# A change to a kernel

A Trainium2 kernel in raw Bass for eight cores. Each change is traced through the code before it is run; then its result is given, and at the end why.

## The inputs

From the reference program:

~~~python
kernel_name = 'mk_seq_postln_d1_jaxref_1024_14341f'
def setup_inputs(seed: int = 0):
    np.random.seed(seed)
    _w = jnp.asarray
    def _L0_attn_setup():
        import jax, jax.numpy as jnp
        import numpy as np
        B, S, H = (2, 8192, 1024)
        NUM_HEADS = 16
        HEAD_DIM = H // NUM_HEADS
        KERNEL = 7
        DILATION = 1
        SCALE = 1.0 / np.sqrt(HEAD_DIM)
        key = jax.random.key(seed)
        ks = jax.random.split(key, 9)
        init = 0.02
        return {'hidden_states': jax.random.normal(ks[0], (B, S, H), dtype=jnp.float32), 'w_q': jax.random.normal(ks[1], (H, H), dtype=jnp.float32) * init, 'b_q': jnp.zeros((H,), dtype=jnp.float32), 'w_k': jax.random.normal(ks[2], (H, H), dtype=jnp.float32) * init, 'b_k': jnp.zeros((H,), dtype=jnp.float32), 'w_v': jax.random.normal(ks[3], (H, H), dtype=jnp.float32) * init, 'b_v': jnp.zeros((H,), dtype=jnp.float32), 'w_o': jax.random.normal(ks[4], (H, H), dtype=jnp.float32) * init, 'b_o': jnp.zeros((H,), dtype=jnp.float32)}
    _L0_attn_in = _L0_attn_setup()
    def _L0_ffn_setup():
        import jax, jax.numpy as jnp
        import numpy as np
        B, T, C, E, K = (4, 4096, 1024, 8, 2)
        H = 4 * C
        key = jax.random.key(seed)
        ks = jax.random.split(key, 7)
        s = 0.02
        return {'x': jax.random.normal(ks[0], (B, T, C), jnp.float32), 'gate_w': jax.random.normal(ks[1], (C, E), jnp.float32) * s, 'gate_b': jnp.zeros((E,), jnp.float32), 'w1': jax.random.normal(ks[2], (E, C, H), jnp.float32) * s, 'b1': jnp.zeros((E, H), jnp.float32), 'w2': jax.random.normal(ks[3], (E, H, C), jnp.float32) * s, 'b2': jnp.zeros((E, C), jnp.float32)}
    _L0_ffn_in = _L0_ffn_setup()
    _d = {
        "L0_attn_hidden_states": _L0_attn_in["hidden_states"],
        "L0_attn_w_q": _L0_attn_in["w_q"],
        "L0_attn_b_q": _L0_attn_in["b_q"],
        "L0_attn_w_k": _L0_attn_in["w_k"],
        "L0_attn_b_k": _L0_attn_in["b_k"],
        "L0_attn_w_v": _L0_attn_in["w_v"],
        "L0_attn_b_v": _L0_attn_in["b_v"],
        "L0_attn_w_o": _L0_attn_in["w_o"],
        "L0_attn_b_o": _L0_attn_in["b_o"],
        "L0_ffn_gate_w": _L0_ffn_in["gate_w"],
        "L0_ffn_gate_b": _L0_ffn_in["gate_b"],
        "L0_ffn_w1": _L0_ffn_in["w1"],
        "L0_ffn_b1": _L0_ffn_in["b1"],
        "L0_ffn_w2": _L0_ffn_in["w2"],
        "L0_ffn_b2": _L0_ffn_in["b2"],
    }
    _x0 = _d["L0_attn_hidden_states"]
    _d["L0_attn_hidden_states"] = jax.random.normal(jax.random.fold_in(jax.random.key(seed), 1), (2, 8192, 1024), dtype=_x0.dtype)
    del _x0
    return _d
~~~

## The kernel

This version passes the check below. Parts that the changes do not touch are left out, as marked.

~~~python
import numpy as np
from contextlib import ExitStack
import concourse.bass as bass
import concourse.mybir as mybir
from concourse.bass_utils import run_bass_kernel_spmd
from concourse.alu_op_type import AluOpType
F32 = mybir.dt.float32
BF16 = mybir.dt.bfloat16
I32 = mybir.dt.int32
AF = mybir.ActivationFunctionType
AX = mybir.AxisListType
SEQ = 8192
D = 1024
CORE_T = 2048
NE = 8
HF = 4096
NG = 4
GCOLS = 1024
NEG = -1.0e30
BQ = 58
NBLK = 36
NSTEP = NBLK // 2
CHUNKS = ((0, 8), (8, 16), (16, 24), (24, 32), (32, 36))
WC = 470
OTR = 512
ENGS = ("pe", "act", "dve", "pool", "sp")
_DEC = {"pe": "tensor", "act": "scalar", "dve": "vector", "pool": "gpsimd", "sp": "sync"}
CAP = 576
ROWS = 2048
XROWS = NE * ROWS
XW = D + 16
ZW = 780
DMA_SEMS = ("sSET", "sSETp", "sXB0", "sXB1", "sXB2", "sXB3", "sWQA", "sWQB", "sWKA", "sWKB",
            "sWV", "sWO", "sXR0", "sXR1", "sXR2", "sXR3", "sZ",
            "sX1S0", "sX1S1", "sX1S2", "sX1S3", "sSC0", "sSC1", "sSC2", "sSC3", "sSC4", "sSC5", "sSC6", "sSC7",
            "sW1_0", "sW1_1", "sW1_2", "sW1_3", "sW2_0", "sW2_1", "sW2_2", "sW2_3",
            "sXG", "sB2", "sYS0", "sYS1", "sYS2", "sYS3", "sYS4", "sG0", "sG1", "sG2", "sG3", "sG4",
            "sRC", "sXL0", "sXL1", "sGA0", "sGA1", "sGB0", "sGB1",
            "sO0", "sO1")
class Prog:
    def __init__(self, nc, stack):
        self.nc = nc
        names = list(DMA_SEMS) + ["sPE", "sACT", "sDVE", "sPL"]
        self.h = {n: stack.enter_context(nc.semaphore(n)) for n in names}
        self.v = {n: 0 for n in names}
        self.q = {e: [] for e in ENGS}
        self.waited = {e: {n: 0 for n in names} for e in ENGS}
        self.floor = {n: 0 for n in names}
    def op(self, eng, fn, waits=(), inc=None, k=1):
        ev = None
        if inc is not None:
            self.v[inc] += k
            ev = (inc, self.v[inc])
        ws = tuple(w for w in waits if w is not None)
        self.q[eng].append((fn, ws, inc, k))
        return ev
    def last(self):
        return [(n, self.v[n]) for n in ("sPE", "sACT", "sDVE", "sPL")]
    def run(self):
        q = self.q
        self.q = {e: [] for e in ENGS}
        nc = self.nc
        for eng, engobj in (("pe", nc.tensor), ("act", nc.scalar), ("dve", nc.vector), ("pool", nc.gpsimd),
                            ("sp", nc.sync)):
            self.emit(eng, engobj, q[eng])
    def barrier(self):
        self.nc.all_engine_barrier()
        for n in self.v:
            if n not in DMA_SEMS:
                self.floor[n] = self.v[n]
    def emit(self, eng, engobj, ops):
        for fn, waits, incname, k in ops:
            for (sn, val) in waits:
                if val <= self.floor[sn]:
                    continue
                if self.waited[eng][sn] >= val:
                    continue
                engobj.wait_ge(self.h[sn], val)
                self.waited[eng][sn] = val
            inst = fn(engobj)
            if incname is not None:
                inst.then_inc(self.h[incname], k)
    def flush(self, name):
        q = self.q
        self.q = {e: [] for e in ENGS}
        with self.nc.Block(name) as blk:
            for eng in ENGS:
                ops = q[eng]
                if not ops:
                    continue
                def body(engobj, ops=ops, eng=eng):
                    self.emit(eng, engobj, ops)
                getattr(blk, _DEC[eng])(body)
        for n in self.v:
            if n not in DMA_SEMS:
                self.floor[n] = self.v[n]
def emit_experts(nc, p, S2, v, w1_ev):
    w1_d, w2_d, b2_d, xg_d, out_d = v["w1_d"], v["w2_d"], v["b2_d"], v["xg_d"], v["out_d"]
    id_bf, b1pc, eps = v["id_bf"], v["b1pc"], v["eps"]
    HC = CAP // 2
    sb2 = lambda n, s, d: S2.enter_context(nc.sbuf_tensor("m_" + n, s, d))
    ps2 = lambda n, s, d: S2.enter_context(nc.psum_tensor("m_" + n, s, d))
    TT = CAP // 128
    REM = CAP - TT * 128
    w1b = v["wA"]
    w2b = [sb2("w2b%d" % i, [128, 8 * D], BF16) for i in range(NG)]
    hT = sb2("hT", [128, 32 * CAP], BF16)
    xgs = sb2("xgs", [128, TT * D + 512], BF16)
    xgT = sb2("xgT", [128, 8 * CAP], BF16)
    zb = [sb2("z%d" % i, [128, D if i < TT else 512], F32) for i in range(TT + 1)]
    b2f = sb2("b2f", [128, D], F32)
    rec = sb2("rec", [128, (TT + 1) * 8], F32)
    dec = [sb2("dec%d" % i, [128, (TT + 1) * 3], F32) for i in range(2)]
    rix = [sb2("rix%d" % i, [128, TT + 1], I32) for i in range(2)]
    dtm = sb2("dtm", [128, (TT + 1) * 4], F32)
    fst = sb2("fst", [128, (TT + 1) * 20], F32)
    pH = [ps2("pH%d" % i, [128, 1024], F32) for i in range(2)]
    pY = [ps2("pY%d" % i, [128, 1024], F32) for i in range(2)]
    done = v["done"]
    def col(e_i, i, t, r0=0, r1=128):
        return dec[e_i % 2][r0:r1, i * (TT + 1) + t: i * (TT + 1) + t + 1]
    w2_ev, h_ev, relu_ev, y_ev, xg_ev, xt_ev, b2_ev, tr_ev, rec_ev, dec_ev = ({} for _ in range(10))
    g_ev, mix_ev, z_ev, ms_ev, ap_ev, st_ev = ({} for _ in range(6))
    limits = {}
    def limit(e, n):
        if n not in limits:
            limits[n] = e.to_reg(n)
        return limits[n]
    def load_w1(e_i, g):
        w1_ev[(e_i, g)] = p.op(
            "pool",
            lambda e: e.dma_start(
                w1b[g][:].rearrange("p (c n) -> p c n", c=8),
                w1_d.ap()[e_i, :, g * GCOLS:(g + 1) * GCOLS].rearrange("(c p) n -> p c n", p=128)),
            waits=[h_ev.get((e_i - 1, g * 8 + 7))] + ([xg_ev[0]] if e_i == 0 else []), inc="sW1_%d" % g, k=16)
    def load_w2(e_i, g):
        w2_ev[(e_i, g)] = p.op(
            "pool",
            lambda e: e.dma_start(
                w2b[g][:].rearrange("p (c n) -> p c n", c=8),
                w2_d.ap()[e_i, g * GCOLS:(g + 1) * GCOLS, :].rearrange("(c p) n -> p c n", p=128)),
            waits=[y_ev.get((e_i - 1, TT, g))] + (done if e_i == 0 else []), inc="sW2_%d" % g, k=16)
    def load_xg(e_i):
        p.op("sp",
             lambda e: e.dma_start(
                 xgs[:, 0:TT * D].bitcast(I32).rearrange("p (t n) -> p t n", t=TT),
                 xg_d.ap()[e_i * ROWS: e_i * ROWS + TT * 128, 0:D // 2].rearrange("(t p) n -> p t n", p=128)),
             waits=[tr_ev.get((e_i - 1, TT))] + (done if e_i == 0 else []), inc="sXG", k=16)
        for h in range(2):
            xg_ev[e_i] = p.op(
                "sp",
                lambda e, h=h: e.dma_start(
                    xgs[h * 64: h * 64 + REM, TT * D: TT * D + 512].bitcast(I32),
                    xg_d.ap()[e_i * ROWS + TT * 128: e_i * ROWS + CAP, h * 256: h * 256 + 256]),
                waits=(), inc="sXG", k=16)
    def load_rec(e_i):
        rb = rec[:].bitcast(I32)
        p.op("sp",
             lambda e: e.dma_start(
                 rb[:, 0:TT * 8].rearrange("p (t n) -> p t n", t=TT),
                 xg_d.ap()[e_i * ROWS: e_i * ROWS + TT * 128, D // 2:XW // 2].rearrange("(t p) n -> p t n", p=128)),
             waits=[dec_ev.get(e_i - 1)] + (done if e_i == 0 else []), inc="sRC", k=16)
        for h in range(2):
            rec_ev[e_i] = p.op(
                "sp",
                lambda e, h=h: e.dma_start(
                    rb[h * 64: h * 64 + REM, TT * 8: TT * 8 + 8],
                    xg_d.ap()[e_i * ROWS + TT * 128: e_i * ROWS + CAP, D // 2:XW // 2]),
                waits=(), inc="sRC", k=16)
    def decode(e_i):
# ... lines 171 to 174 left out
        ix = rix[e_i % 2]
        dv = lambda fn, waits: p.op("dve", fn, waits=waits, inc="sDVE")
        old = [ap_ev.get((e_i - 2, TT)), st_ev.get((e_i - 2, TT))] + (done if e_i == 0 else [])
        em = dv(lambda e: e.tensor_single_scalar(m, code, float(NE - e_i), AluOpType.is_equal),
# ... lines 179 to 190 left out
    def load_b2(e_i):
        b2_ev[e_i] = p.op("sp", lambda e: e.dma_start(b2f[:], b2_d.ap()[e_i:e_i + 1, :].to_broadcast([128, D])),
                          waits=[mix_ev.get((e_i - 1, i)) for i in (TT, TT - 1)] + (done if e_i == 0 else []), inc="sB2", k=16)
    def index(e_i, t):
        ix = rix[e_i % 2][:, t: t + 1]
        if t < TT:
            return out_d.ap(), ix, CORE_T - 1
        return out_d.ap().rearrange("r (h n) -> (r h) n", h=2), ix, 2 * CORE_T - 1
    def fetch(e_i, t):
        src, ix, top = index(e_i, t)
        g_ev[(e_i, t)] = p.op(
            "pool", lambda e: e.indirect_dma_start(
                zb[t][:], None, src, bass.IndirectOffsetOnAxis(ix, 0), bounds_check=limit(e, top), oob_is_err=False),
            waits=[dec_ev[e_i], zero_ev] + [st_ev.get((e_i - 1, i)) for i in range(TT + 1)], inc="sG%d" % t, k=16)
    def store(e_i, t):
        dst, ix, top = index(e_i, t)
        st_ev[(e_i, t)] = p.op(
            "pool", lambda e: e.indirect_dma_start(
                dst, bass.IndirectOffsetOnAxis(ix, 0), zb[t][:], None, bounds_check=limit(e, top), oob_is_err=False),
            waits=[ap_ev[(e_i, t)]], inc="sYS%d" % t, k=16)
    def mix(e_i, t):
        z = zb[t]
        parts = [(0, 128, 0, D)] if t < TT else [(h * 64, h * 64 + 64, h * 512, h * 512 + 512) for h in range(2)]
        for r0, r1, c0, c1 in parts:
            w = col(e_i, 0, t, r0, r1)
            mix_ev[(e_i, t)] = p.op(
                "dve", lambda e, w=w, r0=r0, r1=r1, c0=c0, c1=c1: e.scalar_tensor_tensor(
                    z[r0:r1, 0:c1 - c0], b2f[r0:r1, c0:c1], w, z[r0:r1, 0:c1 - c0], AluOpType.mult, AluOpType.add),
                waits=[g_ev[(e_i, t)], b2_ev[e_i]], inc="sDVE")
    def add_y(e_i, t):
        z, pb, n = zb[t], pY[t % 2], D if t < TT else 512
        c = lambda i, k=1, r0=0, r1=128: fst[r0:r1, t * 20 + i: t * 20 + i + k]
        w, s = col(e_i, 0, t), col(e_i, 1, t)
        dv = lambda fn, waits: p.op("dve", fn, waits=waits, inc="sDVE")
        a = z_ev[(e_i, t)] = dv(lambda e: e.scalar_tensor_tensor(z[:], pb[:, 0:n], w, z[:], AluOpType.mult, AluOpType.add),
                                [y_ev[(e_i, t, NG - 1)], mix_ev[(e_i, t)]])
        for q in range(n // 512):
            b = dv(lambda e, q=q: e.bn_stats(c(6 * q, 6), z[:, q * 512: q * 512 + 512]),
                   [a, ap_ev.get((e_i - 1, t))])
        m = dv(lambda e: e.bn_aggr(c(12, 2), c(0, 6 * (n // 512))), [b])
        if t < TT:
            ms_ev[(e_i, t)] = dv(lambda e: e.scalar_tensor_tensor(
                c(16), c(12), -1.0, s, AluOpType.mult, AluOpType.mult), [m])
        else:
            x1 = dv(lambda e: e.tensor_copy(c(6, 2, 0, 64), c(12, 2, 64, 128)), [m])
            x2 = dv(lambda e: e.tensor_copy(c(6, 2, 64, 128), c(12, 2, 0, 64)), [m])
            s2 = dv(lambda e: e.tensor_add(c(8, 2), c(12, 2), c(6, 2)), [x1, x2])
            d1 = dv(lambda e: e.tensor_sub(c(10), c(12), c(6)), [x1, x2])
            d2 = dv(lambda e: e.scalar_tensor_tensor(c(11), c(10), 0.5, c(10), AluOpType.mult, AluOpType.mult), [d1])
            dv(lambda e: e.tensor_add(c(13), c(9), c(11)), [s2, d2])
            ms_ev[(e_i, t)] = dv(lambda e: e.scalar_tensor_tensor(
                c(16), c(8), -0.5, s, AluOpType.mult, AluOpType.mult), [s2])
    def finish(e_i, t):
        z = zb[t]
        c = lambda i: fst[:, t * 20 + i: t * 20 + i + 1]
        s, o = col(e_i, 1, t), col(e_i, 2, t)
        ac = lambda fn, waits: p.op("act", fn, waits=waits, inc="sACT")
        l = ac(lambda e: e.activation(c(14), c(13), AF.Ln, scale=1.0 if t < TT else 0.5, bias=eps), [ms_ev[(e_i, t)]])
        r = ac(lambda e: e.activation(c(14), c(14), AF.Exp, scale=-0.5), [l])
        k = ac(lambda e: e.activation(c(15), c(14), AF.Identity, scale=s, bias=o), [r])
        b = ac(lambda e: e.activation(c(17), c(16), AF.Identity, scale=c(15)), [k])
        ap_ev[(e_i, t)] = ac(lambda e: e.activation(z[:], z[:], AF.Identity, scale=c(15), bias=c(17)), [b])
    def gather_T(e_i, tt):
        rows = 128 if tt < TT else REM
        bank = pH[tt % 2][:].bitcast(BF16)
        wt = [xg_ev[e_i], xt_ev.get((e_i, tt - 2))] + (done if e_i == 0 else [])
        if tt < 2:
            wt += [relu_ev.get((e_i - 1, 30 + tt)), h_ev.get((e_i - 1, 31))]
        for c in range(8):
            if tt < TT:
                src, idn, o = xgs[:, tt * D + c * 128: tt * D + c * 128 + 128], id_bf[:], c * 128
            else:
                h = c // 4
                src = xgs[h * 64: h * 64 + 64, TT * D + (c % 4) * 128: TT * D + (c % 4) * 128 + 128]
                idn = id_bf[h * 64: h * 64 + 64, h * 64: h * 64 + 64]
                o = h * D + (c % 4) * 128
            last = p.op(
                "pe",
                lambda e, src=src, idn=idn, o=o: e.transpose(bank[:, o: o + rows], src, idn),
                waits=wt if c == 0 else (), inc="sPE" if c == 7 else None)
        tr_ev[(e_i, tt)] = last
        dst = xgT[:].rearrange("p (c n) -> p c n", c=8)[:, :, tt * 128: tt * 128 + rows]
        if tt < TT:
            got = bank[:, 0:D].rearrange("p (c n) -> p c n", c=8)
        else:
            dst = dst.rearrange("p (h c) n -> p h c n", h=2)
            got = bank.rearrange("p (h c n) -> p h c n", h=2, c=8)[:, :, 0:4, 0:rows]
        xt_ev[(e_i, tt)] = p.op(
            "dve", lambda e: e.tensor_copy(dst, got),
            waits=[last, h_ev.get((e_i - 1, 31))], inc="sDVE")
    def up(e_i, j):
        g, b = j // 8, j % 2
        wm = [w1_ev[(e_i, g)]]
        if j >= 2:
            wm.append(relu_ev[(e_i, j - 2)])
        else:
            wm += [xt_ev[(e_i, tt)] for tt in range(TT + 1)]
        for k in range(8):
            for n in range(2):
                last = p.op(
                    "pe",
                    lambda e, k=k, n=n: e.matmul(
                        pH[b][:, n * 512: n * 512 + HC],
                        w1b[g][:, k * GCOLS + (j % 8) * 128: k * GCOLS + (j % 8) * 128 + 128],
                        xgT[:, k * CAP + n * HC: k * CAP + n * HC + HC],
                        start=(k == 0), stop=(k == 7)),
                    waits=wm if (k == 0 and n == 0) else (),
                    inc="sPE" if (k == 7 and n == 1) else None)
        h_ev[(e_i, j)] = last
        relu_ev[(e_i, j)] = p.op(
            "act",
            lambda e: e.activation(
                hT[:, j * CAP:(j + 1) * CAP].rearrange("p (n c) -> p n c", n=2),
                pH[b][:].rearrange("p (n c) -> p n c", n=2)[:, :, 0:HC],
                AF.Relu, bias=b1pc[:, e_i * 32 + j: e_i * 32 + j + 1], scale=1.0),
            waits=[last, y_ev.get((e_i - 1, TT, NG - 1))], inc="sACT")
    def down(e_i, t):
        pb = t % 2
        wm = [relu_ev[(e_i, 31)],
              z_ev.get((e_i, t - 2)) if t >= 2 else z_ev.get((e_i - 1, TT if t == 0 else TT - 1))]
        for j in range(32):
            g = j // 8
            w = (wm if j == 0 else []) + ([w2_ev[(e_i, g)]] if j % 8 == 0 else [])
            for fs in range(2):
                if t < TT:
                    out = pY[pb][:, fs * 512: fs * 512 + 512]
                    lhs = hT[:, j * CAP + t * 128: j * CAP + t * 128 + 128]
                else:
                    out = pY[pb][fs * 64: fs * 64 + REM, 0:512]
                    lhs = hT[:, j * CAP + t * 128: j * CAP + t * 128 + REM]
                last = p.op(
                    "pe",
                    lambda e, out=out, lhs=lhs, fs=fs, j=j, g=g: e.matmul(
                        out, lhs,
                        w2b[g][:, (j % 8) * D + fs * 512: (j % 8) * D + fs * 512 + 512],
                        start=(j == 0), stop=(j == 31)),
                    waits=w if fs == 0 else (),
                    inc="sPE" if (fs == 1 and j % 8 == 7) else None)
            if j % 8 == 7:
                y_ev[(e_i, t, g)] = last
    load_xg(0)
    load_rec(0)
    load_b2(0)
    for tt in range(TT + 1):
        gather_T(0, tt)
    for g in range(NG):
        if (0, g) not in w1_ev:
            load_w1(0, g)
    for z in zb:
        zero_ev = p.op("dve", lambda e, z=z: e.memset(z[:], 0.0), inc="sDVE")
    decode(0)
    load_w2(0, 0)
    for e_i in range(NE):
        nxt = e_i + 1 < NE
        if nxt:
            load_xg(e_i + 1)
            load_rec(e_i + 1)
        for j in range(32):
            up(e_i, j)
            if j == 3:
                if e_i > 0:
                    finish(e_i - 1, TT)
                    store(e_i - 1, TT)
                load_w2(e_i, 1)
                for t in range(TT + 1):
                    fetch(e_i, t)
                load_w2(e_i, 2)
                load_w2(e_i, 3)
            if nxt and j % 8 == 7:
                load_w1(e_i + 1, j // 8)
# ... lines 361 to 364 left out
        for t in range(TT):
            down(e_i, t)
            add_y(e_i, t)
            finish(e_i, t)
            store(e_i, t)
            if nxt:
                gather_T(e_i + 1, t)
                if t == 1:
                    decode(e_i + 1)
        if nxt:
            gather_T(e_i + 1, TT)
        down(e_i, TT)
        add_y(e_i, TT)
        if nxt:
            load_w2(e_i + 1, 0)
    finish(NE - 1, TT)
    store(NE - 1, TT)
    p.op("pool", lambda e: e.nop(), waits=[("sYS%d" % i, p.v["sYS%d" % i]) for i in range(TT + 1)])
    p.run()
    p.barrier()
def emit_combine(nc, p, x1_d, yd_d, out_d, slot, cw, scr, consts, name):
    with ExitStack() as S3:
        sb3 = lambda n, s, d: S3.enter_context(nc.sbuf_tensor(name + "_" + n, s, d))
        NB = 4
        xl = [sb3("x%d" % i, [128, D], F32) for i in range(NB)]
# ... lines 390 to 395 left out
        def fetch(t):
            b, par = t % NB, t % 2
            w = [ap_ev.get(t - NB), r2_ev.get(t - NB)]
            xl_ev[t] = p.op("sp", lambda e: e.dma_start(xl[b][:], x1_d.ap()[t * 128: t * 128 + 128, :]),
                            waits=w + [xl_ev.get(t - 2)], inc="sXL%d" % par, k=16)
            ga_ev[t] = p.op("pool", lambda e: e.indirect_dma_start(
                ya[b][:], None, yd_d.ap(),
                bass.IndirectOffsetOnAxis(slot[:, 2 * t: 2 * t + 1], 0)),
                waits=w + [ga_ev.get(t - 2)], inc="sGA%d" % par, k=16)
            gb_ev[t] = p.op("pool", lambda e: e.indirect_dma_start(
                yb[b][:], None, yd_d.ap(),
                bass.IndirectOffsetOnAxis(slot[:, 2 * t + 1: 2 * t + 2], 0)),
# ... lines 408 to 410 left out
        for t in range(16):
# ... lines 412 to 438 left out
            so_ev[t] = p.op("sp", lambda e, par=par, t=t: e.dma_start(
                out_d.ap()[t * 128: t * 128 + 128, :], og[par][:]),
                waits=[ap_ev[t]], inc="sO%d" % par, k=16)
        p.op("sp", lambda e: e.nop(), waits=[("sO0", p.v["sO0"]), ("sO1", p.v["sO1"])])
        p.flush(name)
def emit_general(nc, p, v):
    w1_d, w2_d, b2_d, b1_d = v["w1_d"], v["w2_d"], v["b2_d"], v["b1pc_d"]
    xg_d, yg_d, cnts, id_bf, cnt_d = (v[n] for n in ("xg_d", "yg_d", "cnts", "id_bf", "cnt_d"))
    why = "a count of at most ROWS tokens"
    most = nc.values_load(cnts[0:1, 8:9], min_val=0, max_val=ROWS, skip_runtime_bounds_check_because=why)
    with nc.If(most > CAP):
        with ExitStack() as S4:
            sb4 = lambda n, s, d: S4.enter_context(nc.sbuf_tensor("g_" + n, s, d))
            ps4 = lambda n, s, d: S4.enter_context(nc.psum_tensor("g_" + n, s, d))
            sem = lambda n: S4.enter_context(nc.semaphore("g" + n))
# ... lines 454 to 478 left out
            for t in range(16):
# ... lines 480 to 485 left out
                nc.gpsimd.wait_ge(fG, 48 + 48 * t)
            nc.sync.dma_start(cnt_d.ap(), cnts[0:1, 0:NE]).then_inc(fX, 16)
            nc.sync.wait_ge(fX, 16)
            nc.all_engine_barrier()
# ... lines 490 to 492 left out
            with nc.Fori(0, NE) as ex:
# ... lines 494 to 501 left out
                with nc.If(n_e > 0):
                    with nc.Fori(0, ROWS // 128) as i:
                        r0 = ex * ROWS + i * 128
                        nc.sync.dma_start(xs[:].bitcast(I32), xg_d.ap()[bass.ds(r0, 128), :]).then_inc(fX, 16)
                        nc.sync.dma_start(b2f[:], b2_d.ap()[bass.ds(ex, 1), :].to_broadcast([128, D])).then_inc(fX, 16)
                        nc.sync.dma_start(b1[:], b1_d.ap()[:, bass.ds(ex * 32, 32)]).then_inc(fX, 16)
# ... lines 508 to 557 left out
                        nc.sync.wait_ge(fD, 1)
                        nc.sync.dma_start(yg_d.ap()[bass.ds(r0, 128), :], ys[:]).then_inc(fS, 16)
                        nc.sync.wait_ge(fS, 16)
                        nc.all_engine_barrier()
# ... lines 562 to 565 left out
def row0(b):
    return BQ * b if b < NBLK - 1 else CORE_T + 6 - 64
class Attn:
    def __init__(self, p, v, sb, ps):
        self.p, self.v = p, v
        self.xb = [sb("xb%d" % i, [128, D], BF16) for i in range(4)]
        self.xT = [sb("xT%d" % i, [128, 8 * WC], BF16) for i in range(2)]
        self.qkT = [[sb("%sT%d" % (n, i), [128, 8 * WC], BF16) for i in range(2)] for n in ("q", "k")]
        self.vw = [sb("vw%d" % i, [128, 512], BF16) for i in range(6)]
        self.smx = sb("smx", [128, D], F32)
        self.pb = [sb("pb%d" % i, [128, D], BF16) for i in range(2)]
        self.pT = sb("pT", [128, D], BF16)
        self.osb = [sb("osb%d" % i, [128, D], BF16) for i in range(2)]
        self.oT = sb("oT", [128, 8 * OTR], BF16)
        self.rtab = sb("rtab", [128, 16 * 8], F32)
        self.bow = sb("bow", [128, D], BF16)
        self.bof = sb("bof", [128, D], F32)
        self.boh = sb("boh", [128, D], BF16)
        self.xr = [sb("xr%d" % i, [128, D], F32) for i in range(4)]
        self.x1b = [sb("x1b%d" % i, [128, XW], BF16) for i in range(8)]
        self.x1T = [sb("x1T%d" % i, [128, D], BF16) for i in range(2)]
        self.mx = [sb("mx%d" % i, [128, 16], F32) for i in range(2)]
        self.sm = [sb("sm%d" % i, [128, 16], F32) for i in range(2)]
        self.st = [sb("st%d" % i, [128, 20], F32) for i in range(4)]
        self.lgs = sb("lgs", [128, 16 * NE], F32)
        self.rw = sb("rw", [128, 8 * 32], F32)
        self.rs = sb("rs", [128, 6 * 4], F32)
        self.rank8 = sb("rank8", [128, 32], F32)
        self.msk = sb("msk", [128, 16 * NE], BF16)
        self.msum = sb("msum", [128, NE], BF16)
        self.pS = ps("pS", [128, 1024], F32)
        self.pO = ps("pO", [128, 1024], F32)
        self.pj = [ps("pj%d" % i, [128, 512], F32) for i in range(2)]
        self.tr = [ps("tr%d" % i, [128, D], BF16) for i in range(2)]
        self.pj_free, self.tr_free = [None, None], [None, None]
        self.npj = self.ntr = 0
        (self.xb_ev, self.xtr, self.xte, self.qk_pe, self.qk_ev, self.v_pe, self.v_ev, self.s_pe, self.sub_ev,
         self.exp_ev, self.rc_ev, self.t_pe, self.pt_ev, self.av_pe, self.no_ev, self.ot_pe, self.ot_ev,
         self.op_pe, self.xr_ev, self.xa_ev, self.ap_ev, self.xs_ev, self.cb_ev, self.x1_pe, self.x1_ev,
         self.g_pe, self.lg_ev, self.sc_ev, self.mx_ev, self.sm_ev, self.bn_ev) = ({} for _ in range(31))
        self.rt_ev = None
        self.rp_ev = None
        self.tiles = []
        for c, (b0, b1) in enumerate(CHUNKS):
            r, end = row0(b0), row0(b1 - 1) + 64
            i = 0
            while r < end:
                n = min(128, end - r)
                self.tiles.append((c, i, r, n))
                r, i = r + n, i + 1
    def pj_bank(self):
        self.npj += 1
        return (self.npj - 1) % 2
    def tr_bank(self):
        self.ntr += 1
        return (self.ntr - 1) % 2
    def cols(self, c):
        b0, b1 = CHUNKS[c]
        return row0(b1 - 1) + 64 - row0(b0)
    def chunk_of(self, b):
        return [c for c, (b0, b1) in enumerate(CHUNKS) if b0 <= b < b1][0]
    def load_x(self, n):
        c, i, r, rows = self.tiles[n]
        b = n % 4
        self.xb_ev[n] = self.p.op(
            "pool", lambda e: e.dma_start(self.xb[b][0:rows, :], self.v["xh_d"].ap()[r:r + rows, :]),
            waits=[self.xtr.get(n - 4)], inc="sXB%d" % b, k=16)
# ... lines 633 to 655 left out
        wt = self.v["wA"][w]
# ... lines 657 to 677 left out
        wt = self.v["wA"][2]
# ... lines 679 to 724 left out
    def exps(self, u):
        self.exp_ev[u] = self.p.op(
            "act", lambda e: e.activation(self.pb[u % 2][:], self.smx[:], AF.Exp),
            waits=[self.sub_ev[u], self.t_pe.get(u - 2), self.sm_ev.get(u - 2)], inc="sACT")
    def sums(self, u):
        sm = self.sm[u % 2]
        s = self.sm_ev[u] = self.p.op(
            "dve", lambda e: e.reduce_sum(sm[:], self.pb[u % 2][:].rearrange("p (h w) -> p h w", h=16),
                                          axis=AX.X),
            waits=[self.exp_ev[u], self.no_ev.get(u - 2)], inc="sDVE")
        self.rc_ev[u] = self.p.op("dve", lambda e: e.reciprocal(sm[:], sm[:]), waits=[s], inc="sDVE")
    def p_trans(self, u):
        k = self.tr_bank()
        for d in range(8):
            ev = self.p.op(
                "pe", lambda e, d=d: e.transpose(self.tr[k][:, d * 128: d * 128 + 128],
                                                 self.pb[u % 2][:, d * 128: d * 128 + 128],
                                                 self.v["id_bf"][:]),
                waits=[self.exp_ev[u], self.tr_free[k]] if d == 0 else (), inc="sPE" if d == 7 else None)
        self.t_pe[u] = ev
        self.pt_ev[u] = self.tr_free[k] = self.p.op(
            "act", lambda e: e.copy(self.pT[:], self.tr[k][:]),
            waits=[ev, self.av_pe.get(u - 1)], inc="sACT")
# ... lines 748 to 789 left out
        first = segs[0][0]
# ... lines 791 to 801 left out
    def value_bias(self):
        p, v = self.p, self.v
        for f in range(2):
            k = self.pj_bank()
            for part in range(2):
                for d in range(8):
                    ev = p.op(
                        "pe", lambda e, d=d, part=part, k=k, f=f: e.matmul(
                            self.pj[k][:], v["bvw"][part][:, d * 128: d * 128 + 128],
                            v["wA"][3][:, d * D + f * 512: d * D + f * 512 + 512],
                            start=(part == 0 and d == 0), stop=(part == 1 and d == 7)),
                        waits=[self.pj_free[k], v["w_ev"][3], v["bvw_ev"]] if (d == 0 and part == 0) else (),
                        inc="sPE" if (d == 7 and part == 1) else None)
            self.bo_ev = self.pj_free[k] = p.op(
                "dve", lambda e, k=k, f=f: e.tensor_add(v["bo"][:, f * 512: f * 512 + 512], self.pj[k][:],
                                                        v["bo"][:, f * 512: f * 512 + 512]),
                waits=[ev, v["ev_setup"]], inc="sDVE")
        dv = lambda fn, waits: p.op("dve", fn, waits=waits, inc="sDVE")
        h = dv(lambda e: e.tensor_copy(self.boh[:], v["bo"][:]), [self.bo_ev])
        r = dv(lambda e: e.tensor_sub(self.bof[:], v["bo"][:], self.boh[:]), [h])
# ... lines 822 to 827 left out
    def load_res(self, t):
        b = t % 4
        self.xr_ev[t] = self.p.op(
            "sp", lambda e: e.dma_start(self.xr[b][:], self.v["xh_d"].ap()[t * 128 + 3: t * 128 + 131, :]),
            waits=[self.xs_ev.get(t - 4), self.cb_ev.get(t - 4)], inc="sXR%d" % b, k=16)
    def o_proj(self, t, halves=(0, 1)):
# ... lines 834 to 836 left out
        wt = self.v["wA"][3]
        step = ((128 * t + 127) // BQ) // 2
        bn = []
        for f in halves:
            k = self.pj_bank()
            for d in range(8):
                ev = p.op(
                    "pe", lambda e, d=d, f=f, k=k: e.matmul(
                        self.pj[k][:], self.oT[:, d * OTR + (t * 128) % OTR: d * OTR + (t * 128) % OTR + 128],
                        wt[:, d * D + f * 512: d * D + f * 512 + 512], start=(d == 0), stop=False),
                    waits=[self.pj_free[k], self.ot_ev[step], self.v["w_ev"][3]] if d == 0 else ())
            ev = p.op(
                "pe", lambda e, f=f, k=k: e.matmul(
# ... lines 850 to 859 left out
        self.bn_ev[t] = bn[-1]
    def norm(self, t, cast):
        p = self.p
        b, st = t % 4, self.st[t % 4]
# ... lines 864 to 911 left out
    def route_masks(self, t0, n):
        p = self.p
        dv = lambda fn, w: p.op("dve", fn, waits=w, inc="sDVE")
        g3 = lambda ap: ap.rearrange("p (g e) -> p g e", e=NE)
        rw = [g3(self.rw[:, i * 32: i * 32 + n * NE]) for i in range(8)]
# ... lines 917 to 962 left out
    def route_slots(self, t0, n):
        p = self.p
        dv = lambda fn, w: p.op("dve", fn, waits=w, inc="sDVE")
        g3 = lambda ap: ap.rearrange("p (g e) -> p g e", e=NE)
        rw = [g3(self.rw[:, i * 32: i * 32 + n * NE]) for i in range(8)]
        rs = [self.rs[:, i * 4: i * 4 + n] for i in range(6)]
        sl = self.v["slot"][:].rearrange("p (t k) -> p t k", k=2)
        pos = g3(self.pj[self.rk][:, 0:n * NE])
        f = dv(lambda e: e.tensor_mul(rw[6], pos, rw[1]), [self.rp_ev])
        e = self.pj_free[self.rk] = dv(lambda e: e.tensor_mul(rw[7], pos, rw[4]), [self.rp_ev])
        f = dv(lambda e: e.reduce_max(sl[:, t0:t0 + n, 0], rw[6], axis=AX.X), [f])
        s_ev = dv(lambda e: e.reduce_max(sl[:, t0:t0 + n, 1], rw[7], axis=AX.X), [e, f])
        rec = self.rtab[:].rearrange("p (t n) -> p t n", n=8)
        g_ev = dv(lambda e: e.tensor_tensor(rec[:, t0:t0 + n, 4], sl[:, t0:t0 + n, 0], sl[:, t0:t0 + n, 1],
                                            AluOpType.is_gt), [s_ev])
        for t in range(t0, t0 + n):
# ... lines 979 to 981 left out
            for q in range(2):
                self.sc_ev[t] = p.op(
                    "pool", lambda e, t=t, q=q, x1b=x1b: e.indirect_dma_start(
                        self.v["xg_d"].ap(),
                        bass.IndirectOffsetOnAxis(self.v["slot"][:, 2 * t + q: 2 * t + q + 1], 0), x1b[:].bitcast(I32), None),
                    waits=[r_ev, self.cb_ev[t], self.v["z_done"][0]], inc="sSC%d" % (t % 8), k=16)
        self.rt_ev = r_ev
        for g in range(n):
            self.ms_ev = dv(lambda e, g=g: e.tensor_add(self.msum[:], self.msum[:],
                                                        self.msk[:, (t0 + g) * NE:(t0 + g + 1) * NE]),
                            [self.rp_ev, self.ms_ev])
    def counts(self):
        p = self.p
        k = self.pj_bank()
        cnts = self.v["cnts"]
        ev = p.op("pe", lambda e: e.matmul(self.pj[k][:, 0:8], self.v["rt"][:, 128:256], self.msum[:],
                                           start=True, stop=True), waits=[self.ms_ev, self.pj_free[k]], inc="sPE")
        f = p.op("dve", lambda e: e.tensor_sub(self.rw[:, 0:8], self.pj[k][:, 0:8], self.v["consts"][:, 12:20]),
                 waits=[ev, self.rt_ev], inc="sDVE")
        p.op("dve", lambda e: e.tensor_copy(cnts[:, 0:8], self.rw[:, 0:8]), waits=[f], inc="sDVE")
        c = p.op("dve", lambda e: e.reduce_max(self.rs[:, 0:1], self.rw[:, 0:8], axis=AX.X),
                 waits=[f], inc="sDVE")
        p.op("dve", lambda e: e.tensor_copy(cnts[:, 8:9], self.rs[:, 0:1]), waits=[c], inc="sDVE")
def emit_attention(p, v, sb, ps):
    a = Attn(p, v, sb, ps)
    w_ev = v["w_ev"]
    wA = v["wA"]
    def load_w(key, i, src, sem, c0, c1):
        w_ev[key] = p.op("pool", lambda e: e.dma_start(
            wA[i][:].rearrange("p (c n) -> p c n", c=8)[:, :, c0:c1],
            src.ap().rearrange("(c p) n -> p c n", p=128)[:, :, c0:c1]), inc=sem, k=16)
    a.ms_ev = p.op("dve", lambda e: e.tensor_scalar(a.msum[:], v["consts"][:, 12:20], 1.0 / 128, None, AluOpType.mult),
                   waits=[v["ev_setup"]], inc="sDVE")
    a.rt_ev = None
    for n in range(4):
        a.load_x(n)
    load_w((0, 0), 0, v["wq_d"], "sWQA", 0, 512)
    load_w((0, 1), 0, v["wq_d"], "sWQB", 512, 1024)
    for n in range(4):
        a.x_trans(n)
    for n in range(4, 8):
        a.load_x(n)
    load_w((1, 0), 1, v["wk_d"], "sWKA", 0, 512)
    load_w((1, 1), 1, v["wk_d"], "sWKB", 512, 1024)
    load_w(2, 2, v["wv_d"], "sWV", 0, 1024)
    load_w(3, 3, v["wo_d"], "sWO", 0, 1024)
# ... lines 1028 to 1043 left out
    for c, w0, s0, s1 in ((1, 1, 0, 2), (2, 0, 3, 6), (3, 0, 7, 10), (4, 0, 11, 12)):
        units = [(c, w, j) for w in range(w0, 2) for j in range(8)]
        for i, x in enumerate(units):
            fill.setdefault(s0 + i * (s1 - s0 + 1) // len(units), []).append(x)
    avail = {}
    for t in range(16):
        avail.setdefault(((128 * t + 127) // BQ) // 2 + 1, []).append(t)
    xts = {2: list(range(8, 12)), 6: list(range(12, 16)), 10: list(range(16, len(a.tiles)))}
    groups = {3: (0, 4), 7: (4, 4), 11: (8, 4)}
    done_op, masks, ranks = [], None, None
    nres = 0
    for u in range(NSTEP - 1):
# ... lines 1056 to 1068 left out
        for t in done_op:
            a.norm(t, "pool")
        f = fill.get(u, [])
        for x in f[:2]:
# ... lines 1073 to 1092 left out
        done_op = avail.get(u, [])
        for n in xts.get(u, [])[2:]:
            a.x_trans(n)
        for n in xts.get(u, []):
            if n + 4 < len(a.tiles):
                a.load_x(n + 4)
        while nres < 16 and nres < len(a.op_pe) + 3:
            a.load_res(nres)
            nres += 1
        if 1 <= u <= 4:
            for ex in (2 * u - 2, 2 * u - 1):
                zero_list(p, v, ex)
        if u == 12:
            for g in range(2):
                v["w1_ev"][(0, g)] = p.op(
                    "pool", lambda e, g=g: e.dma_start(
                        wA[g][:].rearrange("p (c n) -> p c n", c=8),
                        v["w1_d"].ap()[0, :, g * GCOLS:(g + 1) * GCOLS].rearrange("(c p) n -> p c n", p=128)),
                    waits=[a.qk_pe[(4, g, 7)]], inc="sW1_%d" % g, k=16)
        if u == 15:
            v["w1_ev"][(0, 2)] = p.op(
                "pool", lambda e: e.dma_start(
                    wA[2][:].rearrange("p (c n) -> p c n", c=8),
                    v["w1_d"].ap()[0, :, 2 * GCOLS:3 * GCOLS].rearrange("(c p) n -> p c n", p=128)),
                waits=[a.v_pe[NBLK - 1]], inc="sW1_2", k=16)
    u = NSTEP - 1
# ... lines 1119 to 1140 left out
    a.route_slots(14, 2)
    a.counts()
    v["done"] += p.last() + [("sSC%d" % i, p.v["sSC%d" % i]) for i in range(8)] + [
        ("sX1S%d" % i, p.v["sX1S%d" % i]) for i in range(4)]
    p.run()
def zero_lists(p, v, a):
    z = p.op("dve", lambda e: e.memset(v["zz"][:], 0), inc="sDVE")
    v["z_done"].append(z)
    tab = a.rtab[:].rearrange("p (t n) -> p t n", n=8)
    m = p.op("dve", lambda e: e.memset(a.rtab[:], 0.0), inc="sDVE")
    a.rt_ev = p.op("dve", lambda e: e.tensor_single_scalar(tab[:, :, 0], v["tokf"], 1.0, AluOpType.add),
                   waits=[m, v["ev_setup"]], inc="sDVE")
def zero_list(p, v, ex):
    zdst = v["xg_d"].ap()[ex * ROWS: ex * ROWS + CAP, :].rearrange("r n -> (r n)").rearrange(
        "(p r c) -> p r c", p=128, c=ZW)
    v["z_done"][0] = p.op("sp", lambda e: e.dma_start(
        zdst, v["zz"][:].unsqueeze(1).to_broadcast([128, CAP * XW // 2 // 128 // ZW, ZW])),
        waits=[v["z_done"][0]], inc="sZ", k=16)
def build_nc():
    nc = bass.Bass("TRN2", target_bir_lowering=False)
    xh_d = nc.dram_tensor("xh", [CORE_T + 6, D], F32, kind="ExternalInput")
    wq_d = nc.dram_tensor("wq", [D, D], F32, kind="ExternalInput")
    wk_d = nc.dram_tensor("wk", [D, D], F32, kind="ExternalInput")
    wv_d = nc.dram_tensor("wv", [D, D], F32, kind="ExternalInput")
    wo_d = nc.dram_tensor("wo", [D, D], F32, kind="ExternalInput")
    w1_d = nc.dram_tensor("w1", [NE, D, HF], F32, kind="ExternalInput")
    w2_d = nc.dram_tensor("w2", [NE, HF, D], F32, kind="ExternalInput")
    gw_d = nc.dram_tensor("gw_r", [128, NE * 8], F32, kind="ExternalInput")
    b1pc_d = nc.dram_tensor("b1_pc", [128, NE * 32], F32, kind="ExternalInput")
    bqk_d = nc.dram_tensor("bqk_pc", [128, 16], F32, kind="ExternalInput")
    bv_d = nc.dram_tensor("bv_pc", [128, 8], F32, kind="ExternalInput")
    bo_d = nc.dram_tensor("bo", [1, D], F32, kind="ExternalInput")
    gb_d = nc.dram_tensor("gb", [1, NE], F32, kind="ExternalInput")
    b2_d = nc.dram_tensor("b2", [NE, D], F32, kind="ExternalInput")
    rt_d = nc.dram_tensor("rt", [128, 256], F32, kind="ExternalInput")
    masks_d = nc.dram_tensor("masks", [128, 3 * 64], F32, kind="ExternalInput")
    consts_d = nc.dram_tensor("consts", [128, 44], F32, kind="ExternalInput")
    ident_d = nc.dram_tensor("ident", [128, 128], F32, kind="ExternalInput")
    out_d = nc.dram_tensor("out", [CORE_T, D], F32, kind="ExternalOutput")
    xg_d = nc.dram_tensor("xg", [XROWS, XW // 2], I32)
    yg_d = nc.dram_tensor("yg", [XROWS, D], F32)
    x1_d = nc.dram_tensor("x1d", [CORE_T, D], F32)
    cnt_d = nc.dram_tensor("cntd", [1, NE], I32)
    with ExitStack() as S0:
        sbp = lambda n, s, d: S0.enter_context(nc.sbuf_tensor("s_" + n, s, d))
        p = Prog(nc, S0)
        id_bf = sbp("id_bf", [128, 128], BF16)
        consts = sbp("consts", [128, 44], F32)
        b1pc = sbp("b1pc", [128, NE * 32], F32)
        slot = sbp("slot", [128, 32], I32)
        cw = sbp("cw", [128, 32], F32)
        cnts = sbp("cnts", [128, 16], I32)
        scr = sbp("scr", [128, 16], F32)
        eps, neg, tokf, half = consts[:, 0:1], consts[:, 1:2], consts[:, 24:40], consts[:, 40:41]
        w_ev, w1_ev, done = {}, {}, []
        with ExitStack() as SW:
            wA = [SW.enter_context(nc.sbuf_tensor("s_wA%d" % i, [128, 8 * D], BF16)) for i in range(4)]
            with ExitStack() as SA:
                sb = lambda n, s, d: SA.enter_context(nc.sbuf_tensor("a_" + n, s, d))
                ps = lambda n, s, d: SA.enter_context(nc.psum_tensor("a_" + n, s, d))
                masks = sb("masks", [128, 3 * 64], F32)
                bqk = sb("bqk", [128, 16], F32)
                bv = sb("bv", [128, 8], F32)
                bo = sb("bo", [128, D], F32)
                gb = sb("gb", [128, NE], F32)
                gwb = sb("gwb", [128, NE * 8], BF16)
                rt = sb("rt", [128, 256], BF16)
                zz = sb("zz", [128, ZW], I32)
                for dst, src in ((bqk[:], bqk_d.ap()), (masks[:], masks_d.ap()), (consts[:], consts_d.ap()),
# ... lines 1210 to 1212 left out
                                 (b1pc[:], b1pc_d.ap())):
                    ev_setup = p.op("sp", lambda e, dst=dst, src=src: e.dma_start(dst, src), inc="sSET", k=16)
                for dst, src in ((id_bf[:], ident_d.ap()), (gwb[:], gw_d.ap()), (rt[:], rt_d.ap())):
                    ev_setup_p = p.op("pool", lambda e, dst=dst, src=src: e.dma_start(dst, src),
                                      inc="sSETp", k=16)
                bvr = sb("bvr", [128, 8], F32)
# ... lines 1219 to 1225 left out
                emit_attention(p, locals(), sb, ps)
            with ExitStack() as S2:
                emit_experts(nc, p, S2, locals(), w1_ev)
        emit_general(nc, p, locals())
        p.op("sp", lambda e: e.nop(), waits=[("sO0", p.v["sO0"]), ("sO1", p.v["sO1"])])
        p.flush("fin")
    return nc
def _make_masks(chunk):
    i = np.arange(128)[:, None]
    w = np.arange(64)[None, :]
    band = np.abs(w - i % 64) <= 3
    first = band & ((w >= 3) | (i >= 64)) if chunk == 0 else band
    last = band & ((w <= 60) | (i < 64)) if chunk == 3 else band
    return np.concatenate([np.where(m, 0.0, NEG) for m in (first, band, last)], axis=1).astype(np.float32)
# ... lines 1240 to 1268 left out
        r0 = batch * SEQ + chunk * CORE_T
# ... lines 1270 to 1284 left out
~~~

## The check

Each version is built for the chip and then run in the instruction-level simulator with its race detector on. The run must end, and the outputs must be finite and agree with the reference within bounds. A version can fail by a data race, a semaphore race, a deadlock, NaN or inf, wrong values, a read of memory that it has not written, or a refusal by the build. The simulator fills memory that was never written with NaN and refuses most reads of bytes that still belong to an earlier tile. The race detector takes semaphore waits and drains, with what follows from them, as order. Queue order serves between TensorE's matmuls and transposes, except in the row-tile case below; on another engine it does not order a compute instruction's write after an earlier compute instruction's read, whatever the distance. It also counts as data races, when nothing orders them, two engines on one PSUM bank and 32-partition quadrant, reads included; two matmuls from different row tiles of one tiling mode into one bank and quadrant; and two Pool instructions in which different Q7 cores both read or both write the same 16 partitions, the cores being counted from each operand's start partition. A wait on an engine's compute instruction covers its earlier compute instructions. Most reads of SBUF or PSUM bytes last written under another tensor's name are refused, padding included.

## Change 1, to the kernel above

~~~diff
--- before.py
+++ after.py
@@ -27,6 +27,7 @@
 _DEC = {"pe": "tensor", "act": "scalar", "dve": "vector", "pool": "gpsimd", "sp": "sync"}
 CAP = 576
 ROWS = 2048
+WIDTHS = (576, 544, 512)
 XROWS = NE * ROWS
 XW = D + 16
 ZW = 780
@@ -34,9 +35,12 @@
             "sWV", "sWO", "sXR0", "sXR1", "sXR2", "sXR3", "sZ",
             "sX1S0", "sX1S1", "sX1S2", "sX1S3", "sSC0", "sSC1", "sSC2", "sSC3", "sSC4", "sSC5", "sSC6", "sSC7",
             "sW1_0", "sW1_1", "sW1_2", "sW1_3", "sW2_0", "sW2_1", "sW2_2", "sW2_3",
-            "sXG", "sB2", "sYS0", "sYS1", "sYS2", "sYS3", "sYS4", "sG0", "sG1", "sG2", "sG3", "sG4",
+            "sXG", "sPC", "sWC", "sB2", "sYS0", "sYS1", "sYS2", "sYS3", "sYS4", "sG0", "sG1", "sG2", "sG3", "sG4",
             "sRC", "sXL0", "sXL1", "sGA0", "sGA1", "sGB0", "sGB1",
             "sO0", "sO1")
+class Choice:
+    def __init__(self, count, cols, ops, mode):
+        self.count, self.cols, self.ops, self.mode = count, cols, ops, mode
 class Prog:
     def __init__(self, nc, stack):
         self.nc = nc
@@ -70,6 +74,9 @@
                 self.floor[n] = self.v[n]
     def emit(self, eng, engobj, ops):
         for fn, waits, incname, k in ops:
+            if isinstance(fn, Choice):
+                self.choose(eng, engobj, fn, 0)
+                continue
             for (sn, val) in waits:
                 if val <= self.floor[sn]:
                     continue
@@ -80,6 +87,18 @@
             inst = fn(engobj)
             if incname is not None:
                 inst.then_inc(self.h[incname], k)
+    def choose(self, eng, engobj, f, i):
+        was = dict(self.waited[eng])
+        if i + 1 == len(f.cols):
+            f.mode["cols"] = f.cols[i]
+            self.emit(eng, engobj, f.ops)
+            return
+        with engobj.If(f.count[0] > f.cols[i + 1]):
+            f.mode["cols"] = f.cols[i]
+            self.emit(eng, engobj, f.ops)
+        self.waited[eng] = was
+        with engobj.Else():
+            self.choose(eng, engobj, f, i + 1)
     def flush(self, name):
         q = self.q
         self.q = {e: [] for e in ENGS}
@@ -117,6 +136,15 @@
     pH = [ps2("pH%d" % i, [128, 1024], F32) for i in range(2)]
     pY = [ps2("pY%d" % i, [128, 1024], F32) for i in range(2)]
     done = v["done"]
+    mode = {"cols": CAP}
+    rows_of = [[] for _ in range(NE)]
+    def counts():
+        def fn(e):
+            for i in range(NE):
+                rows_of[i].append(nc.values_load(
+                    v["cnts"][0:1, i:i + 1], engines=[mybir.EngineType.PE], min_val=0, max_val=ROWS,
+                    skip_runtime_bounds_check_because="a count of at most ROWS tokens"))
+        p.op("pe", fn, waits=[v["cnt_ev"][0]])
     def col(e_i, i, t, r0=0, r1=128):
         return dec[e_i % 2][r0:r1, i * (TT + 1) + t: i * (TT + 1) + t + 1]
     w2_ev, h_ev, relu_ev, y_ev, xg_ev, xt_ev, b2_ev, tr_ev, rec_ev, dec_ev = ({} for _ in range(10))
@@ -134,6 +162,14 @@
                 w1_d.ap()[e_i, :, g * GCOLS:(g + 1) * GCOLS].rearrange("(c p) n -> p c n", p=128)),
             waits=[h_ev.get((e_i - 1, g * 8 + 7))] + ([xg_ev[0]] if e_i == 0 else []), inc="sW1_%d" % g, k=16)
     def load_w2(e_i, g):
+        if (e_i, g) in v["cast"]:
+            w2_ev[(e_i, g)] = p.op(
+                "sp",
+                lambda e: e.dma_start(
+                    w2b[g][:].rearrange("p (c n) -> p c n", c=8),
+                    v["wc_d"].ap()[v["cast"][(e_i, g)]].rearrange("(c p) n -> p c n", p=128)),
+                waits=[("sPC", p.v["sPC"]), y_ev.get((e_i - 1, TT, g))], inc="sWC", k=16)
+            return
         w2_ev[(e_i, g)] = p.op(
             "pool",
             lambda e: e.dma_start(
@@ -253,7 +289,7 @@
     def gather_T(e_i, tt):
         rows = 128 if tt < TT else REM
         bank = pH[tt % 2][:].bitcast(BF16)
-        wt = [xg_ev[e_i], xt_ev.get((e_i, tt - 2))] + (done if e_i == 0 else [])
+        wt = [xg_ev[e_i], xt_ev.get((e_i, tt - 2))] + (done + [clear_ev] if e_i == 0 else [])
         if tt < 2:
             wt += [relu_ev.get((e_i - 1, 30 + tt)), h_ev.get((e_i - 1, 31))]
         for c in range(8):
@@ -290,9 +326,9 @@
                 last = p.op(
                     "pe",
                     lambda e, k=k, n=n: e.matmul(
-                        pH[b][:, n * 512: n * 512 + HC],
+                        pH[b][:, n * 512: n * 512 + (HC if n == 0 else mode["cols"] - HC)],
                         w1b[g][:, k * GCOLS + (j % 8) * 128: k * GCOLS + (j % 8) * 128 + 128],
-                        xgT[:, k * CAP + n * HC: k * CAP + n * HC + HC],
+                        xgT[:, k * CAP + n * HC: k * CAP + (HC if n == 0 else mode["cols"])],
                         start=(k == 0), stop=(k == 7)),
                     waits=wm if (k == 0 and n == 0) else (),
                     inc="sPE" if (k == 7 and n == 1) else None)
@@ -318,16 +354,24 @@
                 else:
                     out = pY[pb][fs * 64: fs * 64 + REM, 0:512]
                     lhs = hT[:, j * CAP + t * 128: j * CAP + t * 128 + REM]
+                def fn(e, out=out, lhs=lhs, fs=fs, j=j, g=g):
+                    n, full = 512, t < TT or mode["cols"] > TT * 128
+                    if not full:
+                        if fs == 0 or j % 8 != 7:
+                            return None
+                        n = REM
+                    return e.matmul(
+                        out[:, 0:n], lhs, w2b[g][:, (j % 8) * D + fs * 512: (j % 8) * D + fs * 512 + n],
+                        start=(j == 0 or not full), stop=(j == 31 or not full))
                 last = p.op(
-                    "pe",
-                    lambda e, out=out, lhs=lhs, fs=fs, j=j, g=g: e.matmul(
-                        out, lhs,
-                        w2b[g][:, (j % 8) * D + fs * 512: (j % 8) * D + fs * 512 + 512],
-                        start=(j == 0), stop=(j == 31)),
+                    "pe", fn,
                     waits=w if fs == 0 else (),
                     inc="sPE" if (fs == 1 and j % 8 == 7) else None)
             if j % 8 == 7:
                 y_ev[(e_i, t, g)] = last
+    counts()
+    for i in range(2):
+        clear_ev = p.op("dve", lambda e, i=i: e.memset(pH[i][:, 512:512 + HC], 0.0), waits=done, inc="sDVE")
     load_xg(0)
     load_rec(0)
     load_b2(0)
@@ -345,6 +389,7 @@
         if nxt:
             load_xg(e_i + 1)
             load_rec(e_i + 1)
+        first = len(p.q["pe"])
         for j in range(32):
             up(e_i, j)
             if j == 3:
@@ -374,6 +419,7 @@
         if nxt:
             gather_T(e_i + 1, TT)
         down(e_i, TT)
+        p.q["pe"][first:] = [(Choice(rows_of[e_i], WIDTHS, p.q["pe"][first:], mode), (), None, 1)]
         add_y(e_i, TT)
         if nxt:
             load_w2(e_i + 1, 0)
@@ -998,7 +1044,8 @@
                                            start=True, stop=True), waits=[self.ms_ev, self.pj_free[k]], inc="sPE")
         f = p.op("dve", lambda e: e.tensor_sub(self.rw[:, 0:8], self.pj[k][:, 0:8], self.v["consts"][:, 12:20]),
                  waits=[ev, self.rt_ev], inc="sDVE")
-        p.op("dve", lambda e: e.tensor_copy(cnts[:, 0:8], self.rw[:, 0:8]), waits=[f], inc="sDVE")
+        self.v["cnt_ev"].append(p.op(
+            "dve", lambda e: e.tensor_copy(cnts[:, 0:8], self.rw[:, 0:8]), waits=[f], inc="sDVE"))
         c = p.op("dve", lambda e: e.reduce_max(self.rs[:, 0:1], self.rw[:, 0:8], axis=AX.X),
                  waits=[f], inc="sDVE")
         p.op("dve", lambda e: e.tensor_copy(cnts[:, 8:9], self.rs[:, 0:1]), waits=[c], inc="sDVE")
@@ -1012,6 +1059,12 @@
             src.ap().rearrange("(c p) n -> p c n", p=128)[:, :, c0:c1]), inc=sem, k=16)
     a.ms_ev = p.op("dve", lambda e: e.tensor_scalar(a.msum[:], v["consts"][:, 12:20], 1.0 / 128, None, AluOpType.mult),
                    waits=[v["ev_setup"]], inc="sDVE")
+    def cast_w2(e_i, g, h):
+        i = v["cast"].setdefault((e_i, g), len(v["cast"]))
+        r0 = h * GCOLS // 2
+        p.op("pool", lambda e: e.dma_start(
+            v["wc_d"].ap()[i, r0:r0 + GCOLS // 2, :],
+            v["w2_d"].ap()[e_i, g * GCOLS + r0:g * GCOLS + r0 + GCOLS // 2, :]), inc="sPC", k=16)
     a.rt_ev = None
     for n in range(4):
         a.load_x(n)
@@ -1102,6 +1155,8 @@
         if 1 <= u <= 4:
             for ex in (2 * u - 2, 2 * u - 1):
                 zero_list(p, v, ex)
+        if u < 12:
+            cast_w2(1 + u // 2, 3, u % 2)
         if u == 12:
             for g in range(2):
                 v["w1_ev"][(0, g)] = p.op(
@@ -1179,6 +1234,7 @@
     out_d = nc.dram_tensor("out", [CORE_T, D], F32, kind="ExternalOutput")
     xg_d = nc.dram_tensor("xg", [XROWS, XW // 2], I32)
     yg_d = nc.dram_tensor("yg", [XROWS, D], F32)
+    wc_d = nc.dram_tensor("wc", [6, GCOLS, D], BF16)
     x1_d = nc.dram_tensor("x1d", [CORE_T, D], F32)
     cnt_d = nc.dram_tensor("cntd", [1, NE], I32)
     with ExitStack() as S0:
@@ -1190,9 +1246,10 @@
         slot = sbp("slot", [128, 32], I32)
         cw = sbp("cw", [128, 32], F32)
         cnts = sbp("cnts", [128, 16], I32)
+        cnt_ev = []
         scr = sbp("scr", [128, 16], F32)
         eps, neg, tokf, half = consts[:, 0:1], consts[:, 1:2], consts[:, 24:40], consts[:, 40:41]
-        w_ev, w1_ev, done = {}, {}, []
+        w_ev, w1_ev, cast, done = {}, {}, {}, []
         with ExitStack() as SW:
             wA = [SW.enter_context(nc.sbuf_tensor("s_wA%d" % i, [128, 8 * D], BF16)) for i in range(4)]
             with ExitStack() as SA:
~~~

### Trace

1. The hunks in order.
   - `WIDTHS`, semaphores `sPC` and `sWC`, and class `Choice`.
   - `emit` and `choose`: an If/Else per expert on an engine, with `waited` saved and restored.
   - `counts()`: PE reads `cnts[0:1, i:i+1]`.
   - `load_w2`: some loads move to SP, from DRAM `wc_d`, on `sWC`.
   - `gather_T(0, ·)` waits `clear_ev`; two DVE memsets clear `pH[i][:, 512:800]`.
   - `up`: the second half takes `cols - 288` columns.
   - `down`: tile 4 shrinks at width 512.
   - PE ops of one expert are wrapped in `Choice`.
   - `cnt_ev` is recorded, `cast_w2` issues Pool DMAs in attention, and `wc_d` is `[6, 1024, 1024]` BF16.

2. Names. Names. `cnt_ev = []` and `cast = {}` exist in `build_nc` before the `locals()` calls, and the snapshots hold the same objects. `wc_d` is defined earlier too. `rows_of[e_i]` is a list filled when `counts()` is emitted, ahead of every `Choice` on PE, and `f.count[0]` is read only at emission. `counts()` is the first PE op in `emit_experts`. Its `fn` returns None with no increment, so `then_inc` is not reached.

3. Is `cnts` ready for PE? The copy into `cnts[:, 0:8]` increments sDVE and PE waits that event. The later copy writes column 8 only. PE reads columns 0 to 7, so nothing overlaps.

4. Does `waited` stay right across branches? At expert 0, `was` is copied, the width-576 branch updates `waited`, it is put back, and the Else recurses through 544 and 512. All three emit the same op tuples with the same waits, so a wait seen only in an untaken branch is never assumed. After the construct, `waited` holds what the last branch waited, which equals the others.

5. Do all branches increment alike? In `down(e, 4)` at width 512, `fn` returns None when `fs == 0 or j % 8 != 7`. The increment exists only at `fs == 1 and j % 8 == 7`, where a matmul is returned: j = 7, 15, 23, 31, four increments in each branch. Waits sit on fs = 0 ops, and `emit` issues them before calling `fn`, so z_ev(e, 2) is still waited. The slice `p.q["pe"][first:]` also holds `gather_T(e+1, ·)`, present in all three branches. Counts agree.

6. Uncovered PSUM. At width 512, `up` writes pH[b] columns 0:288 and 512:736. The relu reads 0:288 and 512:800, so 736:800 is left over. Could this be NaN at expert 0? `clear_ev` memsets 512:800 of both buffers to 0.0, as fp32 by DVE, which is legal in PSUM.

7. Could the transposes put raw bf16 pairs there? Tiles 0 to 3 write bf16 columns 0:1024, which is fp32 0:512. Tile 4 goes to pH[0] with h = 1: o = 1024 + 3·128 = 1408, and 64 columns end at 1472, which is fp32 column 736. The leftover begins exactly at 736. At width 544 it is 768:800. It therefore holds zeros or an earlier, wider expert's finite sums. A `first_mm` matmul clears bits over the bank and not data, as the Trainium skill's PSUM page states, so the values survive.

8. Ordering of the memsets. They wait `done`, which carries the last PE, ACT, DVE and Pool events, so attention's use of that PSUM is finished. Each first transpose of `gather_T(0, tt)` waits `clear_ev`, the second memset, and this covers the first. The relu follows through PE's increment. No two engines share a bank here without order.

9. The short tile 4. Operands: out is `pY[0][64:128, 0:64]`, lhs is hT with 64 columns, and rhs is `w2b[g]` from 7·1024 + 512 for 64 columns. M = 64 at column tile 64, one bank, legal. Each has start and stop true. `add_y` reads all 128 rows of columns 0:512; the rest was written by `down(e, 2)` into bank 0 of pY[0], so it is finite and under the same name.

10. Does that stale data reach the output? Width 512 is chosen only when the count is at most 512, so ranks 512 to 575 are unfilled. Their records come from `zero_list`, whose code is 0, while `decode` compares with `NE - e_i`, at least 1. The lines forming weight and index are left out; the printed mask is false for those rows. The unchanged design already has to keep padding rows out of `out_d`. Width 544 likewise drops only ranks 544 and up. The base `consts[:, 12:20]` is added in msum and subtracted in `counts`, so the count is plain.

11. Does w2b[g] stay protected at width 512? `load_w2(e+1, g)` waits y_ev(e, 4, g), now the j = 8g+7 matmul. The skill's TensorE page says matmuls complete in program order, so the earlier tiles' reads of w2b[g] are finished too. The relu of e+1 waits y_ev(e, 4, 3), and every hT read is ahead of it.

12. The cast path. u = 0..11 gives experts 1 to 6, g = 3, halves 0 and 1: six slots of `wc_d`, rows 0:512 and 512:1024, all written. The fp32 to bf16 cast is issued from Pool, which the skill's DMA page requires. Twelve DMAs add 192 to `sPC`. They may be in flight together, but the only wait is for 192, the full total, so no partial fill can meet it. `w2_d` is input, and no writes to `wc_d` overlap.

13. The SP load. For e = 1 it waits sPC 192 and y_ev(0, 4, 3), then adds 16 to `sWC`. PE waits 16 at j = 24 of `down(1, 0)`. The e = 2 load waits y_ev(1, 4, 3), after PE met 16, so increments of two loads never mix. At e = 6 the value is 96. Expert 0 and expert 7 use `sW2_3`, values 16 and 32, still consistent. The dtype is bf16 on both sides, so SP may issue it.

14. Could SP's order make a cycle? In trip e, SP holds load_xg(e+1) on tr_ev(e, 4), load_rec(e+1) on dec_ev(e), then this load on y_ev(e-1, 4, 3). All belong to work queued before or at the start of trip e. The b2 load is among left-out lines; its wait on mix_ev(e-1) is earlier still. PE's `up(e, ·)` needs none of trip e's w2. No cycle.

15. Space: SBUF and PSUM gain no tensors, and two semaphores bring the printed program set to 64. Whether `engobj.If` and `engobj.Else` build as used, with the PE-only `values_load`, is builder behaviour that the printed lines do not settle.

16. Weighing: no fault follows from the printed lines. The riskiest new access is the relu's read of pH columns 736:800 at width 512; it is closed by `e.memset(pH[i][:, 512:512 + HC], 0.0)` with `clear_ev` in `gather_T`, and by the transposes ending at 736. The forecast is a pass, with the remaining doubt on the engine-level If/Else.

Verdict before the run: it passes the check (chance of passing: 82 in 100).

### Result

The version passed the check. It also gave the right result on a Trainium2 chip.

## Why change 1 passed

A near version read memory that it had not written, or went out of bounds:

~~~text
RuntimeError: Attempt to read data for psum tensor m_pH0 (id: 7) accessed memory that's potentially conflicting with
  - a_pS (line 1255, 
~~~

From that version to this one:

~~~diff
--- before.py
+++ after.py
@@ -39,5 +39,5 @@
             "sRC", "sXL0", "sXL1", "sGA0", "sGA1", "sGB0", "sGB1",
             "sO0", "sO1")
-class Fork:
+class Choice:
     def __init__(self, count, cols, ops, mode):
         self.count, self.cols, self.ops, self.mode = count, cols, ops, mode
@@ -75,6 +75,6 @@
     def emit(self, eng, engobj, ops):
         for fn, waits, incname, k in ops:
-            if isinstance(fn, Fork):
-                self.fork(eng, engobj, fn, 0)
+            if isinstance(fn, Choice):
+                self.choose(eng, engobj, fn, 0)
                 continue
             for (sn, val) in waits:
@@ -88,5 +88,5 @@
             if incname is not None:
                 inst.then_inc(self.h[incname], k)
-    def fork(self, eng, engobj, f, i):
+    def choose(self, eng, engobj, f, i):
         was = dict(self.waited[eng])
         if i + 1 == len(f.cols):
@@ -99,5 +99,5 @@
         self.waited[eng] = was
         with engobj.Else():
-            self.fork(eng, engobj, f, i + 1)
+            self.choose(eng, engobj, f, i + 1)
     def flush(self, name):
         q = self.q
@@ -290,5 +290,5 @@
         rows = 128 if tt < TT else REM
         bank = pH[tt % 2][:].bitcast(BF16)
-        wt = [xg_ev[e_i], xt_ev.get((e_i, tt - 2))] + (done if e_i == 0 else [])
+        wt = [xg_ev[e_i], xt_ev.get((e_i, tt - 2))] + (done + [clear_ev] if e_i == 0 else [])
         if tt < 2:
             wt += [relu_ev.get((e_i - 1, 30 + tt)), h_ev.get((e_i - 1, 31))]
@@ -371,4 +371,6 @@
                 y_ev[(e_i, t, g)] = last
     counts()
+    for i in range(2):
+        clear_ev = p.op("dve", lambda e, i=i: e.memset(pH[i][:, 512:512 + HC], 0.0), waits=done, inc="sDVE")
     load_xg(0)
     load_rec(0)
@@ -418,5 +420,5 @@
             gather_T(e_i + 1, TT)
         down(e_i, TT)
-        p.q["pe"][first:] = [(Fork(rows_of[e_i], WIDTHS, p.q["pe"][first:], mode), (), None, 1)]
+        p.q["pe"][first:] = [(Choice(rows_of[e_i], WIDTHS, p.q["pe"][first:], mode), (), None, 1)]
         add_y(e_i, TT)
         if nxt:
~~~

The weak place is the second PSUM bank of each `pH`. In the narrow branches `up` writes `mode["cols"] - HC` columns there: 224 at width 512 (512:736) and 256 at width 544 (512:768). The relu still reads 512:800 through `[:, :, 0:HC]`. The transposes do not fill the gap: in `pH[0]` the last one ends at bf16 1472, which is fp32 column 736, and in `pH[1]` they stay below 512. At expert 0 the tail would therefore hold bytes written under an attention tensor's name.

The near version differs by the rename, the two memsets of `pH[i][:, 512:512 + HC]` and the wait on `clear_ev`. Its message names a read of `m_pH0` that conflicts with `a_pS`. The reader is likely expert 0's relu in a narrow branch, since the message names no instruction. In this version the memset writes those bytes under the `pH` name. `waits=done` puts it after attention, and `clear_ev` in `gather_T` puts it before the first transposes.

The deciding rule is the check's: most reads of bytes last written under another tensor's name are refused. The full-width kernel wrote all of 512:800 before the read. Later narrow experts find zeros or earlier finite sums, since the skill's PSUM page says that `first_mm` clears bits, not data. How the near version behaves on a chip is not run.

The trace in hindsight. The forecast was right. Steps 6 to 8 decided it: the tail 736:800, the transposes that end at 736, and the memsets ordered by `done` and `clear_ev`. The near version's message confirms that this was the real risk, though step 6 asked about NaN where the near run was stopped by the ownership rule. Recounted: four increments per branch in `down(e, 4)`, 192 on `sPC`, 96 on `sWC`, 64 semaphores. Step 10 rested on left-out lines of `decode` for the weight and index, and on the contents of `rt` and `consts`. Step 14 rested on the unseen b2 load. The pass settles step 15's doubt that `engobj.If`, `engobj.Else` and the PE-only `values_load` build.

To carry over. When a branch narrows what matmuls write to PSUM but a shared reader keeps its full width, work out the unwritten columns and find who last wrote them under that tensor's name, and what orders that write before the first read.
